# A change to a kernel

A Trainium2 kernel in raw Bass. Each change is traced through the code before it is run; then its result is given, and at the end why.

## The inputs

The reference program's inputs, by name, type and shape:

~~~text
x: float32 [4, 512, 512]
ctx_2048: float32 [4, 1024, 512]
mask_BxS2_bf1: bool [4, 1024]
L0_xattn_ln1_w: float32 [512]
L0_xattn_ln1_b: float32 [512]
L0_xattn_ln2_w: float32 [512]
L0_xattn_ln2_b: float32 [512]
L0_xattn_maa_x: float32 [512]
L0_xattn_maa_w1: float32 [512, 160]
L0_xattn_maa_w2: float32 [5, 32, 512]
L0_xattn_maa_stack: float32 [5, 512]
L0_xattn_time_decay: float32 [512]
L0_xattn_decay_w1: float32 [512, 64]
L0_xattn_decay_w2: float32 [64, 512]
L0_xattn_faaaa: float32 [32, 16]
L0_xattn_Wr: float32 [512, 512]
L0_xattn_Wk: float32 [512, 512]
L0_xattn_Wv: float32 [512, 512]
L0_xattn_Wg: float32 [512, 512]
L0_xattn_Wo: float32 [512, 512]
L0_xattn_gn_w: float32 [512]
L0_xattn_gn_b: float32 [512]
L0_xattn_ffn_maa_k: float32 [512]
L0_xattn_ffn_maa_r: float32 [512]
L0_xattn_ffn_Wk: float32 [512, 512]
L0_xattn_ffn_Wr: float32 [512, 512]
L0_xattn_ffn_Wv: float32 [512, 512]
L1_xattn_Wq: float32 [512, 512]
L1_xattn_Wk: float32 [512, 512]
L1_xattn_Wv: float32 [512, 512]
L1_xattn_Wo: float32 [512, 512]
L1_xattn_ln_gamma: float32 [512]
L1_xattn_ln_beta: float32 [512]
L1_xattn_gate: float32 [1]
~~~

## The kernel

This version passes the check below. Parts that the changes do not touch are left out, as marked.

~~~python
from contextlib import ExitStack
import numpy as np
import concourse.bass as bass
from concourse import mybir
F32 = mybir.dt.float32
F32R = mybir.dt.float32r
U8 = mybir.dt.uint8
ALU = mybir.AluOpType
ACT = mybir.ActivationFunctionType
AX = mybir.AxisListType
P = 128
B = 4
L = 512
E = 512
ET = E // P
S2 = 1024
H0, D0 = 32, 16
HT = P // D0
H1, D1 = 16, 32
G = H1 * D1 // P
GH = P // D1
KT = S2 // P
MIX, DEC = 32, 64
# ... lines 24 to 31 left out
QUAD = 32
# ... lines 33 to 43 left out
C_HSUM = C_BONUS + P
# ... lines 45 to 51 left out
def shape_constants():
# ... lines 53 to 63 left out
    for n in range(ND):
        for h in range(HT):
            c[key_head == h, C_ROW + n * QUAD + n * HT + h] = 1.0
# ... lines 67 to 69 left out
    c[:, C_ONE + G:C_ONE + D1] = 1.0
    for g in range(G):
        c[:, C_ONE + g * D1 + g] = 1.0
        for j in range(GH):
            c[D1 * j + g, C_ABC + g * P + D1 * j:C_ABC + g * P + D1 * (j + 1)] = 1.0
    return c
class Count:
    def __init__(self, *stages):
        self.per, self.first = 0, {}
        for name, n in stages:
            self.first[name] = self.per
            self.per += n
    def __call__(self, b, name, i=0):
        return b * self.per + self.first[name] + i + 1
MIXES = [("decay", 1), ("receptance", 3), ("key", 0), ("gate", 4), ("value", 2)]
PAIR = 2
NPAIR = D0 // PAIR
NU = ET * NPAIR
def time_mix(nc, ctx, a, x2_dram):
    def sb(name, shape, dt=F32):
        return ctx.enter_context(nc.sbuf_tensor(name, shape, dt))
    def sem(name):
        return ctx.enter_context(nc.semaphore(name))
# ... lines 93 to 99 left out
    WEIGHTS = [("receptance", "Wr"), ("key", "Wk"), ("gate", "Wg"), ("value", "Wv"), ("wo", "Wo"),
               ("ffn_k", "fWk"), ("ffn_r", "fWr"), ("ffn_v", "fWv")]
    W = {n: sb(f"w_{n}", [P, ET, E]) for n, _ in WEIGHTS}
# ... lines 103 to 105 left out
    sq = sb("sq", [P, ET, L])
# ... lines 107 to 120 left out
    kv = sq[:].rearrange("p (u i) l -> p u i l", u=2)
# ... lines 122 to 127 left out
    bank = ctx.enter_context(nc.psum_tensor("bank", [P, 8, L], F32))
# ... lines 129 to 140 left out
    squared = sem("squared")
# ... lines 142 to 178 left out
    squares = Count(("norm1", ET), ("head", ET), ("norm2", ET))
    inversions = Count(("norm1", 1), ("head", 1), ("norm2", 1))
    norms = Count(("norm1", ET), ("norm2", ET))
    MEAN, VAR, HIDDEN, DECAY_IN, HEAD_VAR = 0, 1, 2, 0, 4
    MIX_BANK, OUT_BANK = 4, 6
# ... lines 184 to 190 left out
    def _(sp):
# ... lines 192 to 195 left out
        def load_state(b):
            for to, name in ((s0, "s0"), (prev, "prev")):
                sp.dma_start(to[:], a[name][bass.ds(b, 1)].rearrange("o p t d -> (o p) t d")).then_inc(state_loaded, 16)
        load_x(0)
        load_state(0)
        for q in range(4):
            src = a["maa_w2"].rearrange("(i r) n -> r i n", r=MIX)
            rows = slice(MIX * q, MIX * (q + 1))
            sp.dma_start(r_sb[rows, :, :], src[:, 0:4, :]).then_inc(maa2_loaded, 16)
            sp.dma_start(k_sb[rows, 0, :], src[:, 4, :]).then_inc(maa2_loaded, 16)
# ... lines 206 to 208 left out
        for name, src in WEIGHTS:
            sp.dma_start(W[name][:], a[src].rearrange("(t p) n -> p t n", p=P)).then_inc(consts_loaded, 16)
        def stack_hidden(b):
            sp.wait_ge(hid_split, b + 1)
            for i in range(4):
                rows = slice(MIX * i, MIX * (i + 1))
                for q in range(4):
                    sp.dma_start(hid_stack[i][MIX * q:MIX * (q + 1), :].bitcast(F32),
                                 (hid_hi, hid_lo)[q % 2][rows, :].bitcast(F32)).then_inc(hid_stacked, 16)
# ... lines 218 to 231 left out
    def _(pool):
        with pool.Fori(0, B) as b:
            for u in range(NU):
                m = u // NPAIR
                pool.wait_ge(st_first, b * NU + u + 1)
                pool.wait_ge(st_ready, b * NU + u + 1)
                if u < 2:
                    pool.wait_ge(bank_filled, fills(b, "value", ET - 1))
                else:
                    pool.wait_ge(rs_used, b * NU + u - 1)
# ... lines 242 to 244 left out
    def _(act):
        act.dma_start(xa[:], a["consts"][:, C_PICK:C_IDENT]).then_inc(pick_loaded, 16)
        act.wait_ge(pick_loaded, 16)
        act.activation(pick[:], xa[:], ACT.Copy).then_inc(pick_ready, 1)
        act.wait_ge(maa2_loaded, 16 * 8)
        act.activation(w_maa2[:, 0:4, :], r_sb[:], ACT.Copy).then_inc(maa2_rounded, 1)
        act.activation(w_maa2[:, 4, :], k_sb[:, 0, :], ACT.Copy).then_inc(maa2_rounded, 1)
        act.wait_ge(vec_loaded, 16)
        def norm(b, q, row):
            for t in range(ET):
                act.wait_ge(dve_read, dve_reads(b, f"mean{q}", t))
                act.activation(sq[:, t, :], xc[:, t, :], ACT.Square).then_inc(squared, 1)
            if q == 1:
                act.wait_ge(state_loaded, b * 32 + 32)
            act.activation(xn[:, :, 0:1], prev[:, :, row:row + 1], ACT.Copy).then_inc(first_ready, 1)
# ... lines 260 to 265 left out
        with act.Fori(0, B) as b:
# ... lines 267 to 270 left out
            act.activation(hid_hi, hid[:], ACT.Copy).then_inc(hid_rounded, 1)
# ... lines 272 to 274 left out
            act.activation(hid_stack[4][0:MIX, :], hide, ACT.Copy).then_inc(hid_rounded, 1)
            act.activation(hid_stack[4][2 * MIX:3 * MIX, :], hide, ACT.Copy).then_inc(hid_rounded, 1)
            act.wait_ge(bank_filled, fills(b, "decay_in"))
            act.activation(dec, bank[0:DEC, DECAY_IN, :], ACT.Tanh).then_inc(act_read, 1)
            for m in range(ET):
                act.wait_ge(bank_filled, fills(b, "receptance", m))
                act.activation(r_sb[:, m, :], bank[:, m, :], ACT.Copy).then_inc(act_read, 1)
# ... lines 282 to 287 left out
            for m in range(ET):
                act.wait_ge(bank_filled, fills(b, "key", m))
                act.activation(k_sb[:, m, :], bank[:, m, :], ACT.Copy).then_inc(act_read, 1)
# ... lines 291 to 293 left out
            for m in range(ET):
                act.wait_ge(bank_filled, fills(b, "value", m))
                act.activation(xc[:, m, :], bank[:, m, :], ACT.Copy)
                act.activation(v_hi[:, m, :], bank[:, m, :], ACT.Copy).then_inc(act_read, 1)
            for u in range(NU):
                m, c = u // NPAIR, (u % NPAIR) * PAIR
                if u >= 2:
                    act.wait_ge(rs_ready, b * NU + u - 1)
                act.activation(st[:, u % 2, :, 0:1], s0[:, m, c:c + PAIR].unsqueeze(2), ACT.Copy).then_inc(st_first, 1)
            for m in range(ET):
                act.wait_ge(dve_read, dve_reads(b, "head_mean", m))
                act.activation(sq[:, m, :], xc[:, m, :], ACT.Square).then_inc(squared, 1)
# ... lines 306 to 316 left out
            for m in range(ET):
                act.wait_ge(act_read, act_reads(b, "ffn_k", m))
                act.activation(k_sb[:, m, :], k_sb[:, m, :], ACT.Square).then_inc(kk_ready, 1)
# ... lines 320 to 323 left out
    def _(dve):
        dve.wait_ge(vec_loaded, 16)
        dve.wait_ge(maa2_rounded, 2)
        half = slice(2 * MIX, 4 * MIX)
        dve.tensor_tensor(w_maa2[half, 0:4, :], r_sb[half, :, :], w_maa2[half, 0:4, :].bitcast(F32),
                          ALU.subtract).then_inc(maa2_ready, 1)
        dve.tensor_tensor(w_maa2[half, 4, :], k_sb[half, 0, :], w_maa2[half, 4, :].bitcast(F32),
                          ALU.subtract).then_inc(maa2_ready, 1)
        def norm(b, q, src):
            dve.wait_ge(bank_filled, fills(b, f"mean{q}"))
            for t in range(ET):
                dve.tensor_tensor(xc[:, t, :], src[:, t, :], bank[:, MEAN, :], ALU.subtract).then_inc(dve_read, 1)
            dve.wait_ge(act_read, act_reads(b, f"var{q}"))
            dve.reciprocal(rstd[:], rstd[:]).then_inc(inverted, 1)
# ... lines 338 to 341 left out
            for t in range(ET):
                dve.wait_ge(xn_ready, norms(b, f"norm{q}", t))
                dve.tensor_tensor(sx[:, t, :], xn[:, t, 0:L], xn[:, t, 1:L + 1], ALU.subtract).then_inc(shifted, 1)
        def kv_pair(b, u):
            m = u // NPAIR
            dve.wait_ge(spread, b * NU + u + 1)
            if u >= 2:
                dve.wait_ge(st_ready, b * NU + u - 1)
# ... lines 350 to 352 left out
        def attention_tile(b, m):
            dve.wait_ge(rs_used, b * NU + NPAIR * (m + 1))
            dve.tensor_tensor(xc[:, m, :], xc[:, m, :], bank[:, OUT_BANK + m % 2, :], ALU.add).then_inc(att_ready, 1)
        with dve.Fori(0, B) as b:
            norm(b, 1, xin)
            for t in range(ET):
                dve.wait_ge(shifted, norms(b, "norm1", t))
                dve.scalar_tensor_tensor(out=sq[:, t, :], in0=sx[:, t, :], scalar=v("maa_x", t),
                                         in1=xn[:, t, 1:L + 1], op0=ALU.mult, op1=ALU.add).then_inc(lora_in, 1)
            dve.wait_ge(hid_rounded, b * 3 + 1)
            dve.tensor_tensor(hid_lo, hid[:], hid_hi.bitcast(F32), ALU.subtract).then_inc(hid_split, 1)
            dve.wait_ge(hid_rounded, b * 3 + 3)
            for q in (1, 3):
                dve.tensor_tensor(hid_stack[4][MIX * q:MIX * (q + 1), :], hide, hid_stack[4][0:MIX, :].bitcast(F32),
                                  ALU.subtract).then_inc(hide_stacked, 1)
            last_use = [("decay_in", 0)] + [(name, ET - 1) for name, _ in MIXES[1:]]
            for s, (name, i) in enumerate(MIXES):
                to = mixed[s % 2]
                if s >= 2:
                    dve.wait_ge(bank_filled, fills(b, *last_use[s - 2]))
                for t in range(ET):
                    dve.wait_ge(mix_filled, b * 5 * ET + s * ET + t + 1)
                    dve.scalar_tensor_tensor(out=to[:, t, :], in0=bank[:, MIX_BANK + t, :], scalar=v(f"maa{i}", t),
                                             in1=sx[:, t, :], op0=ALU.add, op1=ALU.mult).then_inc(mix_read, 1)
                dve.wait_ge(mix_read, b * 5 * ET + s * ET + ET)
                dve.tensor_tensor(to, to, xn[:, :, 1:L + 1], ALU.add).then_inc(mixed_ready, 1)
            for m in range(ET):
                dve.wait_ge(act_read, act_reads(b, "key", m))
                dve.scalar_tensor_tensor(out=sq[:, m, :], in0=r_sb[:, m, :], scalar=v("faaaa", m),
                                         in1=k_sb[:, m, :], op0=ALU.mult, op1=ALU.mult).then_inc(bonus_in, 1)
            for m in range(ET):
                dve.wait_ge(act_read, act_reads(b, "gate", m))
                dve.scalar_tensor_tensor(out=g_sb[:, m, :], in0=g_sb[:, m, :], scalar=1.0, in1=bank[:, m, :],
                                         op0=ALU.add, op1=ALU.mult).then_inc(dve_read, 1)
            for m in range(ET):
                dve.wait_ge(act_read, act_reads(b, "value", m))
                dve.tensor_tensor(v_lo[:, m, :], bank[:, m, :], v_hi[:, m, :].bitcast(F32),
                                  ALU.subtract).then_inc(dve_read, 1)
# ... lines 391 to 395 left out
            for u in range(NU):
                m, c = u // NPAIR, (u % NPAIR) * PAIR
                if u + 1 < NU:
                    kv_pair(b, u + 1)
                dve.wait_ge(kv_ready, b * NU + u + 1)
                if u >= 2:
                    dve.wait_ge(rs_ready, b * NU + u - 1)
                for i in range(PAIR):
                    scan = dve.tensor_tensor_scan(st[:, u % 2, i, 1:L + 1], w_sb[:, m, :], kv[:, u % 2, i, :],
                                                  s0[:, m, c + i:c + i + 1], ALU.mult, ALU.add)
# ... lines 406 to 409 left out
            for m in range(ET):
                dve.wait_ge(bank_filled, fills(b, "head_mean", m))
                dve.tensor_tensor(xc[:, m, :], xc[:, m, :], bank[:, m, :], ALU.subtract).then_inc(dve_read, 1)
            dve.wait_ge(act_read, act_reads(b, "head_var"))
            dve.reciprocal(rstd[0:H0, :], rstd[0:H0, :]).then_inc(inverted, 1)
# ... lines 415 to 421 left out
            for m in range(ET):
                dve.wait_ge(bank_filled, fills(b, "wo", m))
                dve.tensor_tensor(x[:, m, :], xin[:, m, :], bank[:, m, :], ALU.add).then_inc(dve_read, 1)
            norm(b, 2, x)
            dve.wait_ge(shifted, norms(b, "norm2", ET - 1))
            for s, name in enumerate(["ffn_maa_k", "ffn_maa_r"]):
                for t in range(ET):
                    ins = dve.scalar_tensor_tensor(out=mixed[s][:, t, :], in0=sx[:, t, :], scalar=v(name, t),
                                                   in1=xn[:, t, 1:L + 1], op0=ALU.mult, op1=ALU.add)
                ins.then_inc(mixed_ready, 1)
            for m in range(ET):
                dve.wait_ge(bank_filled, fills(b, "ffn_v", m))
                dve.scalar_tensor_tensor(out=w_sb[:, m, :], in0=r_sb[:, m, :], scalar=1.0, in1=bank[:, m, :],
                                         op0=ALU.add, op1=ALU.mult).then_inc(dve_read, 1)
            for m in range(ET):
                dve.wait_ge(dve_read, dve_reads(b, "ffn_v", m))
                dve.scalar_tensor_tensor(out=x[:, m, :], in0=w_sb[:, m, :], scalar=0.5, in1=x[:, m, :],
                                         op0=ALU.mult, op1=ALU.add).then_inc(x2_ready, 1)
    @block.tensor
    def _(pe):
        def rows(to, pairs):
            for n, (lhsT, rhs) in enumerate(pairs):
                ins = pe.matmul(to, lhsT, rhs, start=(n == 0), stop=(n == len(pairs) - 1))
            return ins
        def project(m, weight, src):
            return rows(bank[:, m, :], [(weight[:, t, m * P:(m + 1) * P], src[:, t, :]) for t in range(ET)])
        def norm(b, q, src):
            mean = con[:, C_MEAN:C_MEAN + P]
            rows(bank[:, MEAN, :], [(mean, src[:, t, :]) for t in range(ET)]).then_inc(bank_filled, 1)
            for t in range(ET):
                pe.wait_ge(squared, squares(b, f"norm{q}", t))
                ins = pe.matmul(bank[:, VAR, :], mean, sq[:, t, :], start=(t == 0), stop=(t == ET - 1))
            ins.then_inc(bank_filled, 1)
# ... lines 455 to 461 left out
        def sum_pair(b, u):
            m, c = u // NPAIR, (u % NPAIR) * PAIR
            if u % NPAIR == 0 and m >= 2:
                pe.wait_ge(att_ready, b * ET + m - 1)
            pe.wait_ge(rs_ready, b * NU + u + 1)
            for i in range(PAIR):
                q, n = (c + i) % 4, (c + i) // 4
                ins = pe.matmul(bank[QUAD * q:QUAD * (q + 1), OUT_BANK + m % 2, :],
                                con[:, C_ROW + n * QUAD:C_ROW + (n + 1) * QUAD], rs[:, u % 2, i, :],
                                start=(n == 0), stop=(n == ND - 1))
            ins.then_inc(rs_used, 1)
# ... lines 473 to 475 left out
        with pe.Fori(0, B) as b:
            pe.wait_ge(x_loaded, b * 16 + 16)
            norm(b, 1, xin)
            for n, cols in enumerate((slice(0, P), slice(P, 5 * MIX))):
                for t in range(ET):
                    pe.wait_ge(lora_in, b * ET + t + 1)
                    ins = pe.matmul(bank[0:cols.stop - cols.start, HIDDEN + n, :], w_maa1[:, t, cols], sq[:, t, :],
                                    start=(t == 0), stop=(t == ET - 1))
                ins.then_inc(bank_filled, 1)
# ... lines 485 to 489 left out
            rows(bank[0:DEC, DECAY_IN, :],
# ... lines 491 to 494 left out
            for m in range(ET):
                project(m, W["receptance"], mixed[1]).then_inc(bank_filled, 1)
            for m in range(ET):
                pe.wait_ge(act_read, act_reads(b, "receptance", m))
                rows(bank[:, m, :], [(w_dec2[:, m * P:(m + 1) * P], dec)]).then_inc(bank_filled, 1)
            low_rank(b, 3)
            pe.wait_ge(mixed_ready, b * N_MIXED + 3)
            for m in range(ET):
                pe.wait_ge(act_read, act_reads(b, "decay", m))
                project(m, W["key"], mixed[0]).then_inc(bank_filled, 1)
            low_rank(b, 4)
            pe.wait_ge(mixed_ready, b * N_MIXED + 4)
            for m in range(ET):
                pe.wait_ge(act_read, act_reads(b, "key", m))
                project(m, W["gate"], mixed[1]).then_inc(bank_filled, 1)
            pe.wait_ge(mixed_ready, b * N_MIXED + 5)
            for m in range(ET):
                pe.wait_ge(dve_read, dve_reads(b, "gate", m))
                project(m, W["value"], mixed[0]).then_inc(bank_filled, 1)
            for m in range(ET):
                pe.wait_ge(bonus_in, b * ET + m + 1)
                pe.wait_ge(dve_read, dve_reads(b, "value", m))
                rows(bank[:, m, :], [(con[:, C_BONUS:C_BONUS + P], sq[:, m, :])]).then_inc(bank_filled, 1)
            pe.wait_ge(dve_read, dve_reads(b, "bonus", ET - 1))
            for u in range(NU):
                m, c = u // NPAIR, (u % NPAIR) * PAIR
                if u >= 3:
                    pe.wait_ge(kv_ready, b * NU + u - 2)
                for i in range(PAIR):
# ... lines 524 to 533 stand in the diff
                rows(bank[:, m, :], [(con[:, C_HEAD:C_HEAD + P], xc[:, m, :])]).then_inc(bank_filled, 1)
            for m in range(ET):
                pe.wait_ge(squared, squares(b, "head", m))
                ins = pe.matmul(bank[0:H0, HEAD_VAR, :], con[:, C_HSUM + m * H0:C_HSUM + (m + 1) * H0], sq[:, m, :],
                                start=(m == 0), stop=(m == ET - 1))
            ins.then_inc(bank_filled, 1)
            pe.wait_ge(inverted, inversions(b, "head"))
            for m in range(ET):
                rows(bank[:, m, :], [(con[:, C_HBC + m * P:C_HBC + (m + 1) * P], rstd[:])]).then_inc(bank_filled, 1)
            pe.wait_ge(gated, b * ET + ET)
            for m in range(ET):
                project(m, W["wo"], xc).then_inc(bank_filled, 1)
# ... lines 546 to 548 left out
            for m in range(ET):
                project(m, W["ffn_k"], mixed[0]).then_inc(bank_filled, 1)
            pe.wait_ge(mixed_ready, b * N_MIXED + 7)
            for m in range(ET):
                pe.wait_ge(act_read, act_reads(b, "ffn_k", m))
                project(m, W["ffn_r"], mixed[1]).then_inc(bank_filled, 1)
            pe.wait_ge(kk_ready, b * ET + ET)
            for m in range(ET):
# ... lines 557 to 567 stand in the diff
    def sem(name):
        return ctx.enter_context(nc.semaphore(name))
    vec = sb("vec2", [P, NV])
    ident = sb("ident", [P, P])
    mean_w = sb("mean_w", [P, P])
    one = sb("one", [P, G * D1])
    spread_w = sb("spread_w", [P, G * P])
# ... lines 575 to 581 stand in the diff
    mask8 = sb("mask8", [1, S2], U8)
    maskf = sb("maskf", [1, S2], F32R)
    vals = sb("vals", [P, KT, E])
    k_hi = sb("k_hi", [P, S2], F32R)
    k_lo = sb("k_lo", [P, S2], F32R)
    q_hi = sb("q_hi", [P, L], F32R)
    q_lo = sb("q_lo", [P, L], F32R)
# ... lines 589 to 601 stand in the diff
    c_loaded = sem("c_loaded")
    xq_loaded = sem("xq_loaded")
    xr_loaded = sem("xr_loaded")
    mask_loaded = sem("mask_loaded")
    mask_made = sem("mask_made")
    mask_placed = sem("mask_placed")
    gate_ready = sem("gate_ready")
    mean_filled = sem("mean_filled")
    var_filled = sem("var_filled")
    kq_filled = sem("kq_filled")
    scores_filled = sem("scores_filled")
    max_turned = sem("max_turned")
    values_filled = sem("values_filled")
    sum_spread = sem("sum_spread")
    out_filled = sem("out_filled")
    centred = sem("centred2")
    squared = sem("squared2")
    sd_ready = sem("sd_ready")
    inverted = sem("inverted2")
    scaled = sem("scaled2")
# ... lines 622 to 628 stand in the diff
    max_taken = sem("max_taken")
    max_placed = sem("max_placed")
    values_read = sem("values_read")
    scored = sem("scored")
# ... lines 633 to 638 stand in the diff
    out_stored = sem("out_stored")
    N_CONST = 16 * 9
# ... lines 641 to 646 stand in the diff
        return vec[:, i:i + 1]
    def tile_half(x, t, h):
        return x[:, t, h * L:(h + 1) * L]
    @block.sync
    def _(sp):
        def load(b):
            sp.dma_start(c[:], a["ctxT"][bass.ds(b, 1)].rearrange("o p t l -> (o p) t l")).then_inc(c_loaded, 16)
            sp.dma_start(mask8[:], a["mask"][bass.ds(b, 1)]).then_inc(mask_loaded, 16)
            sp.dma_start(xq[:], x2_dram[bass.ds(b, 1)].rearrange("o p t l -> (o p) t l")).then_inc(xq_loaded, 16)
        def load_residual(b):
            sp.dma_start(xr[:], x2_dram[bass.ds(b, 1)].rearrange("o p t l -> (o p) t l")).then_inc(xr_loaded, 16)
        load(0)
        sp.dma_start(vec[:], a["vecs"]).then_inc(consts_loaded, 16)
        sp.dma_start(mean_w[:], a["consts"][:, C_MEAN:C_MEAN + P]).then_inc(consts_loaded, 16)
        for n in W:
            sp.dma_start(W[n][:], a[n].rearrange("(t p) n -> p t n", p=P)).then_inc(consts_loaded, 16)
        sp.dma_start(ident[:], a["consts"][:, C_IDENT:C_IDENT + P]).then_inc(consts_loaded, 16)
        sp.dma_start(one[:], a["consts"][:, C_ONE:C_ABC]).then_inc(consts_loaded, 16)
# ... lines 665 to 671 stand in the diff
                    for n, part in enumerate(parts):
                        sp.dma_start(to[QUAD * n:QUAD * (n + 1), g % 2, j, :].bitcast(F32),
                                     part[rows, :].bitcast(F32)).then_inc(placed, 16)
            if g < 2:
                sp.wait_ge(mask_made, b + 1)
                for j in range(GH):
                    sp.dma_start(ka[MASK_ROW:MASK_ROW + 1, g, j, :].bitcast(F32),
                                 maskf[:].bitcast(F32)).then_inc(mask_placed, 16)
        def place_max(b, g):
            sp.wait_ge(max_taken, b * G + g + 1)
# ... lines 682 to 730 stand in the diff
                act.activation(rstd[:, h, :], bank[:, h, :], ACT.Sqrt, bias=vec[:, V_EPS:V_EPS + 1]).then_inc(sd_ready, 1)
        def affine(b):
            for h in range(HALF):
                for t in range(ET):
# ... lines 735 to 759 stand in the diff
        def group_out(b, g):
            act.wait_ge(pv_done, b * N_STEP + g * KT + KT)
# ... lines 762 to 788 stand in the diff
    @block.vector
    def _(dve):
        def centre(b):
            dve.wait_ge(mask_loaded, b * 16 + 16)
            dve.tensor_scalar(maskf[:], mask8[:], 1.0, -MASKED, ALU.subtract, ALU.mult).then_inc(mask_made, 1)
            for h in range(HALF):
                dve.wait_ge(mean_filled, b * HALF + h + 1)
                for t in range(ET):
                    dve.tensor_tensor(tile_half(c, t, h), tile_half(c, t, h), bank[:, h, :],
                                      ALU.subtract).then_inc(centred, 1)
        def scale(b):
            for h in range(HALF):
                dve.wait_ge(sd_ready, b * HALF + h + 1)
                dve.reciprocal(rstd[:, h, :], rstd[:, h, :]).then_inc(inverted, 1)
                dve.wait_ge(inverted, b * HALF + h + 1)
# ... lines 804 to 838 stand in the diff
                dve.tensor_tensor(o[:, g, :], o[:, g, :], bank[:, EXP + g, :], ALU.mult).then_inc(o_normed, 1)
            dve.wait_ge(xr_loaded, b * 16 + 16)
            for m in range(ET):
                dve.wait_ge(out_filled, b * ET + m + 1)
# ... lines 843 to 854 stand in the diff
    @block.tensor
    def _(pe):
        def rows(to, pairs):
            for n, (lhsT, rhs) in enumerate(pairs):
                ins = pe.matmul(to, lhsT, rhs, start=(n == 0), stop=(n == len(pairs) - 1))
            return ins
        def means(b):
# ... lines 862 to 898 stand in the diff
        def value_rows(b, i):
            if i >= 4:
# ... lines 901 to 912 stand in the diff
                n = 2 * (g * KT + kt) + u
                if n >= 2:
                    pe.wait_ge(exp_done, b * N_EXP + n - 1)
                for j in (2 * u, 2 * u + 1):
                    ins = pe.matmul(bank[:, EXP + 2 * (n % 2) + j % 2, :], ka[:, g % 2, j, kt * P:(kt + 1) * P],
                                    qa[:, g % 2, j, :], start=True, stop=True)
                ins.then_inc(scored, 1)
        def attend(b, step):
            g, kt = step // KT, step % KT
            pe.wait_ge(exp_done, b * N_EXP + 2 * step + 2)
# ... lines 923 to 961 stand in the diff
                    pe.wait_ge(values_read, (b + 1) * KT + g + 1)
                rows(bank[:, EXP + g, :], [(spread_w[:, g * P:(g + 1) * P], ssum[:])]).then_inc(sum_spread, 1)
            pe.wait_ge(o_normed, b * G + G)
            for m in range(ET):
                rows(bank[:, EXP + m, :], [(W["Wo2"][:, t, m * P:(m + 1) * P], o[:, t, :])
# ... lines 967 to 982 stand in the diff
def build(nc, a, out_dram):
    x2_dram = nc.dram_tensor("x2_dram", [B, P, ET, L], F32, kind="Internal").ap()
    with ExitStack() as ctx:
        time_mix(nc, ctx, a, x2_dram)
    with ExitStack() as ctx:
        cross_attention(nc, ctx, a, x2_dram, out_dram)
def kernel(**inputs):
# ... lines 990 to 997 left out
    rows = [i[t0 + n] for n in ("ln1_w", "ln1_b", "ln2_w", "ln2_b", "maa_x")]
    rows += list(i[t0 + "maa_stack"])
    rows += [i[t0 + "time_decay"], i[t0 + "faaaa"].reshape(E)]
    rows += [i[t0 + "gn_w"][VALUE_ORDER], i[t0 + "gn_b"][VALUE_ORDER]]
    rows += [i[t0 + n] for n in ("ffn_maa_k", "ffn_maa_r")]
    rows += [i[t1 + "ln_gamma"], i[t1 + "ln_beta"]]
    vecs = np.stack(rows).reshape(len(rows), ET, P).transpose(2, 0, 1).reshape(P, len(rows) * ET)
    vecs = np.concatenate([vecs, np.full((P, 1), EPS, np.float32), np.broadcast_to(i[t1 + "gate"], (P, 1))], 1)
    arrays = {
# ... lines 1007 to 1013 left out
        "Wq2": i[t1 + "Wq"].T, "Wk2": i[t1 + "Wk"].T, "Wv2": i[t1 + "Wv"].T, "Wo2": i[t1 + "Wo"].T,
# ... lines 1015 to 1023 left out
~~~

## The check

Each version is built for the chip and then run in the instruction-level simulator with its race detector on. The run must end, and the outputs must be finite and agree with the reference within bounds. A version can fail by a data race, a semaphore race, a deadlock, NaN or inf, wrong values, a read of memory that it has not written, or a refusal by the build. The simulator fills memory that was never written with NaN and refuses most reads of bytes that still belong to an earlier tile.

## Change 1, to the kernel above

~~~diff
--- before.py
+++ after.py
@@ -524,10 +524,10 @@
                     to_d = pick[:, (c + i) * P:(c + i + 1) * P]
                     ins = rows(bank[:, PAIR * (u % 3) + i, :], [(to_d, v_hi[:, m, :]), (to_d, v_lo[:, m, :])])
                 ins.then_inc(spread, 1)
-                if u >= 2:
-                    sum_pair(b, u - 2)
-            sum_pair(b, NU - 2)
-            sum_pair(b, NU - 1)
+                if u >= 3:
+                    sum_pair(b, u - 3)
+            for u in range(NU - 3, NU):
+                sum_pair(b, u)
             pe.wait_ge(kv_ready, b * NU + NU)
             for m in range(ET):
                 pe.wait_ge(att_ready, b * ET + m + 1)
@@ -557,11 +557,20 @@
                 pe.wait_ge(act_read, act_reads(b, "ffn_r", m))
                 project(m, W["ffn_v"], k_sb).then_inc(bank_filled, 1)
             pe.wait_ge(dve_read, dve_reads(b, "ffn_v", ET - 1))
-MAX_ROW, MASK_ROW = 3 * QUAD, 3 * QUAD + 1
+MASK_ROW, MAX_ROW = 3 * QUAD, 3 * QUAD + 1
 HALF = S2 // L
 NS = HALF * GH * ET
 NPT = 3
 N_STEP = G * KT
+SCORE_KT = 4
+FILL_KT = 5
+SUM_KT = 2
+def score_slots(kt):
+    n = NS // (KT - SCORE_KT)
+    return range(n * (kt - SCORE_KT), n * (kt - SCORE_KT + 1)) if kt >= SCORE_KT else range(0)
+def fill_slots(g, kt):
+    return [kt - FILL_KT] if g + 2 < G and FILL_KT <= kt < FILL_KT + 3 else []
+FIRST_SCORES = [range(NS * i // (KT // 2), NS * (i + 1) // (KT // 2)) for i in range(KT // 2)]
 def cross_attention(nc, ctx, a, x2_dram, out_dram):
     def sb(name, shape, dt=F32):
         return ctx.enter_context(nc.sbuf_tensor(name, shape, dt))
@@ -575,7 +584,7 @@
     W = {n: sb(f"w2_{n}", [P, ET, E]) for n in ["Wk2", "Wq2", "Wv2", "Wo2"]}
     tg = sb("tg", [P, 1])
     c = sb("ctx_rows", [P, ET, S2])
-    sq = sb("sq2", [P, ET, S2])
+    sq = sb("sq2", [P, ET, L])
     xq = sb("xq", [P, ET, L])
     xr = sb("xr", [P, ET, L])
     rstd = sb("rstd2", [P, HALF, L])
@@ -589,13 +598,14 @@
     ka = sb("ka", [P, 2, GH, S2], F32R)
     qa = sb("qa", [P, 2, GH, L], F32R)
     pt = sb("pt", [P, NPT, GH, L])
+    acc = sb("acc", [P, GH, L])
     mx = sb("mx", [P, HALF, GH * ET])
     mxx = sb("mxx", [P, GH * ET])
     mt = sb("mt", [GH * ET, P], F32R)
     ssum = sb("ssum", [P, L])
     o = sb("o", [P, G, L])
     bank = ctx.enter_context(nc.psum_tensor("bank2", [P, 8, L], F32))
-    EXP, OUT, SUM = 2, 6, 7
+    EXP, OUT, KQ = 2, 6, 7
     consts_loaded = sem("consts_loaded2")
     rows_zeroed = sem("rows_zeroed")
     rows_set = sem("rows_set")
@@ -622,7 +632,6 @@
     normed = sem("normed2")
     kq_high = sem("kq_high")
     kq_low = sem("kq_low")
-    max_row_clear = sem("max_row_clear")
     placed = sem("placed")
     scores_read = sem("scores_read")
     max_ready = sem("max_ready")
@@ -633,6 +642,9 @@
     exp_done = sem("exp_done")
     pv_done = sem("pv_done")
     o_read = sem("o_read")
+    added = sem("added")
+    summed = sem("summed")
+    sum_kept = sem("sum_kept")
     sum_inverted = sem("sum_inverted")
     o_normed = sem("o_normed")
     out_done = sem("out_done")
@@ -641,6 +653,7 @@
     N_PLACED = 16 * 6 * GH
     N_MASK = 16 * GH
     N_EXP = 2 * N_STEP
+    N_ADD = KT - 1
     block = ctx.enter_context(nc.Block())
     def v(name, t):
         i = VECS.index(name) * ET + t
@@ -665,7 +678,10 @@
         sp.dma_start(spread_w[:], a["consts"][:, C_ABC:NC_]).then_inc(consts_loaded, 16)
         load_residual(0)
         def place_group(b, g):
-            sp.wait_ge(kq_low, (b * G + g) * 3 + 3)
+            if g == 0:
+                sp.wait_ge(kq_low, b * G * 3 + 3)
+            if g >= 2:
+                sp.wait_ge(scored, b * N_EXP + 2 * KT * (g - 1))
             for j in range(GH):
                 rows = slice(QUAD * j, QUAD * (j + 1))
                 for to, parts in ((qa, (q_hi, q_hi, q_lo)), (ka, (k_hi, k_lo, k_hi))):
@@ -682,49 +698,54 @@
             sp.dma_start(qa[MAX_ROW:MAX_ROW + 1, g % 2, :, :].bitcast(F32).rearrange("o j (q l) -> o (j q) l", l=P),
                          mt[:].bitcast(F32)).then_inc(max_placed, 16)
         def batch(b, prepare):
-            for g in range(1, G):
-                place_group(b, g)
-                if g == G - 1 and prepare:
+            for g in range(G):
+                place_max(b, g)
+                if g + 1 < G:
+                    place_group(b, g + 1)
+                if g == 2 and prepare:
                     load(b + 1)
-                place_max(b, g)
             if prepare:
                 place_group(b + 1, 0)
             sp.wait_ge(out_done, b * ET + ET)
             sp.dma_start(out_dram[bass.ds(b, 1)].rearrange("o p t l -> (o p) t l"), xr[:]).then_inc(out_stored, 16)
             if prepare:
-                place_max(b + 1, 0)
                 sp.wait_ge(out_stored, b * 16 + 16)
                 load_residual(b + 1)
         sp.wait_ge(rows_set, 2)
         place_group(0, 0)
-        place_max(0, 0)
         with sp.Fori(0, B - 1) as b:
             batch(b, True)
         batch(B - 1, False)
         sp.wait_ge(out_stored, 16 * B)
     @block.gpsimd
     def _(pool):
-        last = slice(MAX_ROW, P)
+        last = slice(MASK_ROW, P)
         pool.memset(ka[last, :, :, :].bitcast(F32), 0.0).then_inc(rows_zeroed, 1)
         pool.memset(qa[last, :, :, :].bitcast(F32), 0.0).then_inc(rows_zeroed, 1)
         pool.wait_ge(rows_zeroed, 2)
-        pool.memset(ka[MAX_ROW:MASK_ROW + 1, :, :, :].bitcast(F32), -1.0).then_inc(rows_set, 1)
-        pool.memset(qa[MAX_ROW:MASK_ROW + 1, :, :, :].bitcast(F32), 1.0).then_inc(rows_set, 1)
-        pool.wait_ge(rows_set, 2)
+        pool.memset(ka[MASK_ROW:MAX_ROW + 1, :, :, :].bitcast(F32), -1.0).then_inc(rows_set, 1)
+        pool.memset(qa[MASK_ROW:MAX_ROW + 1, :, :, :].bitcast(F32), 1.0).then_inc(rows_set, 1)
         with pool.Fori(0, B) as b:
             for g in range(G):
-                pool.wait_ge(kq_filled, (b * G + g) * 3 + 3)
-                row = qa[MAX_ROW:MAX_ROW + 1, g % 2, :, :]
-                pool.tensor_tensor(row, row.bitcast(F32), row.bitcast(F32), ALU.subtract).then_inc(max_row_clear, 1)
+                for kt in range(1, KT):
+                    step = g * KT + kt
+                    if kt == 1 and g >= 1:
+                        pool.wait_ge(summed, b * G + g)
+                    if kt >= 2:
+                        pool.wait_ge(added, (b * G + g) * N_ADD + kt - 1)
+                    pool.wait_ge(exp_done, b * N_EXP + 2 * step + 2)
+                    before = pt[:, (step - 1) % NPT, :, :] if kt == 1 else acc[:]
+                    pool.tensor_tensor(acc[:], before, pt[:, step % NPT, :, :], ALU.add).then_inc(added, 1)
     @block.scalar
     def _(act):
         act.wait_ge(consts_loaded, N_CONST)
         act.activation(tg[:], vec[:, V_GATE:V_GATE + 1], ACT.Tanh).then_inc(gate_ready, 1)
-        def squares(b):
-            for h in range(HALF):
-                for t in range(ET):
-                    act.wait_ge(centred, b * HALF * ET + h * ET + t + 1)
-                    act.activation(tile_half(sq, t, h), tile_half(c, t, h), ACT.Square).then_inc(squared, 1)
+        def squares(b, h):
+            if h == 1:
+                act.wait_ge(var_filled, b * HALF + 1)
+            for t in range(ET):
+                act.wait_ge(centred, b * HALF * ET + h * ET + t + 1)
+                act.activation(sq[:, t, :], tile_half(c, t, h), ACT.Square).then_inc(squared, 1)
         def deviations(b):
             for h in range(HALF):
                 act.wait_ge(var_filled, b * HALF + h + 1)
@@ -735,25 +756,33 @@
                     act.wait_ge(scaled, b * HALF * ET + h * ET + t + 1)
                     act.activation(tile_half(c, t, h), tile_half(c, t, h), ACT.Identity, scale=v("ln_gamma", t),
                                    bias=v("ln_beta", t)).then_inc(normed, 1)
-        def keys_queries(b, g):
+        def high_part(b, g, i, first=False):
             n = (b * G + g) * 3
-            if g >= 1:
+            if i == 0 and not first:
                 act.wait_ge(placed, (b * G + g) * N_PLACED)
-            for h in range(HALF):
-                act.wait_ge(kq_filled, n + h + 1)
-                act.activation(k_hi[:, h * L:(h + 1) * L], bank[:, h, :], ACT.Copy).then_inc(kq_high, 1)
-            act.wait_ge(kq_filled, n + 3)
-            act.activation(q_hi[:], bank[:, 0, :], ACT.Copy).then_inc(kq_high, 1)
-        def values(b):
-            for i in range(KT):
-                act.wait_ge(values_filled, b * KT + i + 1)
-                act.activation(vals[:, i, :], bank[:, EXP + i % 4, :], ACT.Copy).then_inc(values_read, 1)
+            act.wait_ge(kq_filled, n + i + 1)
+            to = q_hi[:] if i == 2 else k_hi[:, i * L:(i + 1) * L]
+            act.activation(to, bank[:, KQ, :], ACT.Copy).then_inc(kq_high, 1)
+        def values(b, i):
+            act.wait_ge(values_filled, b * KT + i + 1)
+            act.activation(vals[:, i, :], bank[:, EXP + i % 4, :], ACT.Copy).then_inc(values_read, 1)
+        def prepare_first(b, first=False):
+            for i in range(KT // 2):
+                if i < 3:
+                    high_part(b, 0, i, first)
+                values(b, i)
+            for i in range(KT // 2):
+                values(b, KT // 2 + i)
+                if i < 3:
+                    high_part(b, 1, i)
         def exponentials(b, step):
             for u in range(2):
                 n = 2 * step + u
                 act.wait_ge(scored, b * N_EXP + n + 1)
                 if u == 0 and step >= NPT:
                     act.wait_ge(pv_done, b * N_STEP + step - NPT + 1)
+                    g, kt = (step - NPT) // KT, (step - NPT) % KT
+                    act.wait_ge(added, (b * G + g) * N_ADD + max(kt, 1))
                 e = EXP + 2 * (n % 2)
                 act.activation(pt[:, step % NPT, 2 * u:2 * u + 2, :], bank[:, e:e + 2, :], ACT.Exp,
                                scale=SCALE).then_inc(exp_done, 1)
@@ -762,27 +791,28 @@
             act.activation(o[:, g, :], bank[:, OUT, :], ACT.Copy).then_inc(o_read, 1)
         def batch(b, prepare):
             for g in range(G):
-                if g + 1 < G:
-                    keys_queries(b, g + 1)
-                if g >= 1:
-                    group_out(b, g - 1)
                 for kt in range(KT):
                     exponentials(b, g * KT + kt)
+                    if kt == 0 and g >= 1:
+                        group_out(b, g - 1)
+                    for i in fill_slots(g, kt):
+                        high_part(b, g + 2, i)
                     if g == G - 1 and prepare:
                         if kt == 0:
-                            squares(b + 1)
-                        if kt == 3:
+                            squares(b + 1, 0)
+                        if kt == 2:
+                            squares(b + 1, 1)
+                        if kt == 4:
                             deviations(b + 1)
             group_out(b, G - 1)
             if prepare:
                 affine(b + 1)
-                keys_queries(b + 1, 0)
-                values(b + 1)
-        squares(0)
+                prepare_first(b + 1)
+        squares(0, 0)
+        squares(0, 1)
         deviations(0)
         affine(0)
-        keys_queries(0, 0)
-        values(0)
+        prepare_first(0, True)
         with act.Fori(0, B - 1) as b:
             batch(b, True)
         batch(B - 1, False)
@@ -804,35 +834,59 @@
                 for t in range(ET):
                     dve.tensor_tensor(tile_half(c, t, h), tile_half(c, t, h), rstd[:, h, :],
                                       ALU.mult).then_inc(scaled, 1)
-        def keys_queries(b, g):
-            n = (b * G + g) * 3
-            for h in range(HALF):
-                dve.wait_ge(kq_high, n + h + 1)
-                s = slice(h * L, (h + 1) * L)
-                dve.tensor_tensor(k_lo[:, s], bank[:, h, :], k_hi[:, s].bitcast(F32), ALU.subtract).then_inc(kq_low, 1)
-            dve.wait_ge(kq_high, n + 3)
-            dve.tensor_tensor(q_lo[:], bank[:, 0, :], q_hi[:].bitcast(F32), ALU.subtract).then_inc(kq_low, 1)
+        def low_part(b, g, i):
+            dve.wait_ge(kq_high, (b * G + g) * 3 + i + 1)
+            s = slice(i * L, (i + 1) * L)
+            to, high = (q_lo[:], q_hi[:]) if i == 2 else (k_lo[:, s], k_hi[:, s])
+            dve.tensor_tensor(to, bank[:, KQ, :], high.bitcast(F32), ALU.subtract).then_inc(kq_low, 1)
+        def maximum(b, g, i):
+            dve.wait_ge(scores_filled, (b * G + g) * NS + i + 1)
+            n = i // HALF
+            dve.reduce_max(mx[:, i % HALF, n:n + 1], bank[:, (i + 1) % 2, :], AX.X).then_inc(scores_read, 1)
         def maxima(b, g):
             gi = b * G + g
-            for i in range(NS):
-                dve.wait_ge(scores_filled, gi * NS + i + 1)
-                n = i // HALF
-                dve.reduce_max(mx[:, i % HALF, n:n + 1], bank[:, (i + 1) % 2, :], AX.X).then_inc(scores_read, 1)
             dve.wait_ge(scores_read, gi * NS + NS)
             dve.tensor_tensor(mxx[:], mx[:, 0, :], mx[:, 1, :], ALU.max).then_inc(max_ready, 1)
             dve.wait_ge(max_turned, gi + 1)
+            if g + 1 < G:
+                dve.wait_ge(kq_low, gi * 3 + 6)
             dve.tensor_copy(mt[:], bank[0:GH * ET, 1, 0:P]).then_inc(max_taken, 1)
+        def keep_sum(b, g):
+            dve.wait_ge(summed, b * G + g + 1)
+            if g == 0:
+                dve.tensor_copy(ssum[:], bank[:, KQ, :]).then_inc(sum_kept, 1)
+            else:
+                dve.wait_ge(sum_kept, b * G + g)
+                dve.tensor_tensor(ssum[:], ssum[:], bank[:, KQ, :], ALU.add).then_inc(sum_kept, 1)
+        def first_maxima(b):
+            for n, slots in enumerate(FIRST_SCORES):
+                if n < 3:
+                    low_part(b, 1, n)
+                for i in slots:
+                    maximum(b, 0, i)
+            maxima(b, 0)
         def batch(b, prepare):
-            for g in range(1, G):
-                keys_queries(b, g)
-                maxima(b, g)
+            for g in range(G):
+                if g == G - 1 and prepare:
+                    dve.wait_ge(mask_placed, b * 2 * N_MASK + 2 * N_MASK)
+                    centre(b + 1)
+                for kt in range(KT):
+                    if g + 1 < G:
+                        for i in score_slots(kt):
+                            maximum(b, g + 1, i)
+                    for i in fill_slots(g, kt):
+                        low_part(b, g + 2, i)
+                    if kt == SUM_KT and g >= 1:
+                        keep_sum(b, g - 1)
+                if g + 1 < G:
+                    maxima(b, g + 1)
             if prepare:
-                dve.wait_ge(mask_placed, b * 2 * N_MASK + 2 * N_MASK)
-                centre(b + 1)
                 scale(b + 1)
-                keys_queries(b + 1, 0)
-            dve.wait_ge(pv_done, b * N_STEP + N_STEP)
-            dve.reciprocal(ssum[:], bank[:, SUM, :]).then_inc(sum_inverted, 1)
+                for i in range(3):
+                    low_part(b + 1, 0, i)
+            keep_sum(b, G - 1)
+            dve.wait_ge(sum_kept, b * G + G)
+            dve.reciprocal(ssum[:], ssum[:]).then_inc(sum_inverted, 1)
             for g in range(G):
                 dve.wait_ge(sum_spread, b * G + g + 1)
                 dve.wait_ge(o_read, b * G + g + 1)
@@ -843,12 +897,13 @@
                 dve.scalar_tensor_tensor(out=xr[:, m, :], in0=bank[:, EXP + m, :], scalar=tg[:, 0:1],
                                          in1=xr[:, m, :], op0=ALU.mult, op1=ALU.add).then_inc(out_done, 1)
             if prepare:
-                maxima(b + 1, 0)
+                first_maxima(b + 1)
         centre(0)
         scale(0)
-        keys_queries(0, 0)
+        for i in range(3):
+            low_part(0, 0, i)
         dve.wait_ge(gate_ready, 1)
-        maxima(0, 0)
+        first_maxima(0)
         with dve.Fori(0, B - 1) as b:
             batch(b, True)
         batch(B - 1, False)
@@ -862,37 +917,33 @@
             pe.wait_ge(c_loaded, b * 16 + 16)
             for h in range(HALF):
                 rows(bank[:, h, :], [(mean_w[:], tile_half(c, t, h)) for t in range(ET)]).then_inc(mean_filled, 1)
-        def variances(b):
-            for h in range(HALF):
-                for t in range(ET):
-                    if t == 0:
-                        pe.wait_ge(centred, b * HALF * ET + h * ET + ET)
-                    pe.wait_ge(squared, b * HALF * ET + h * ET + t + 1)
-                    ins = pe.matmul(bank[:, h, :], mean_w[:], tile_half(sq, t, h), start=(t == 0), stop=(t == ET - 1))
-                ins.then_inc(var_filled, 1)
-        def keys_queries(b, g):
-            gi, col = b * G + g, slice(g * P, (g + 1) * P)
-            for h in range(HALF):
-                if g >= 1 and h == 1:
-                    pe.wait_ge(max_taken, gi)
-                rows(bank[:, h, :], [(W["Wk2"][:, t, col], tile_half(c, t, h)) for t in range(ET)]).then_inc(kq_filled, 1)
-            pe.wait_ge(kq_low, gi * 3 + 1)
-            rows(bank[:, 0, :], [(W["Wq2"][:, t, col], xq[:, t, :]) for t in range(ET)]).then_inc(kq_filled, 1)
+        def variance(b, h):
+            pe.wait_ge(centred, b * HALF * ET + h * ET + ET)
+            for t in range(ET):
+                pe.wait_ge(squared, b * HALF * ET + h * ET + t + 1)
+                ins = pe.matmul(bank[:, h, :], mean_w[:], sq[:, t, :], start=(t == 0), stop=(t == ET - 1))
+            ins.then_inc(var_filled, 1)
+        def fill(b, g, i):
+            if i >= 1 or g == 1:
+                pe.wait_ge(kq_low, (b * G + g) * 3 + i)
+            weight, src = (W["Wq2"], xq) if i == 2 else (W["Wk2"], c)
+            s = slice(0, L) if i == 2 else slice(i * L, (i + 1) * L)
+            rows(bank[:, KQ, :], [(weight[:, t, g * P:(g + 1) * P], src[:, t, s]) for t in range(ET)]
+                 ).then_inc(kq_filled, 1)
         def scores(b, g, i):
             gi = b * G + g
             if i == 0:
                 pe.wait_ge(placed, gi * N_PLACED + N_PLACED)
-                pe.wait_ge(max_row_clear, gi + 1)
                 if g < 2:
                     pe.wait_ge(mask_placed, b * 2 * N_MASK + (g + 1) * N_MASK)
-            if i < 2:
-                pe.wait_ge(kq_low, gi * 3 + 2 + i)
-            else:
+                if g >= 1:
+                    pe.wait_ge(max_taken, gi)
+            if i >= 2:
                 pe.wait_ge(scores_read, gi * NS + i - 1)
             n, h = i // HALF, i % HALF
             j, qt = n // ET, n % ET
-            pe.matmul(bank[:, (i + 1) % 2, :], qa[:, g % 2, j, qt * P:(qt + 1) * P],
-                      ka[:, g % 2, j, h * L:(h + 1) * L], start=True, stop=True).then_inc(scores_filled, 1)
+            pe.matmul(bank[:, (i + 1) % 2, :], qa[0:MASK_ROW + 1, g % 2, j, qt * P:(qt + 1) * P],
+                      ka[0:MASK_ROW + 1, g % 2, j, h * L:(h + 1) * L], start=True, stop=True).then_inc(scores_filled, 1)
         def turn_maxima(b, g):
             pe.wait_ge(max_ready, b * G + g + 1)
             pe.transpose(bank[0:GH * ET, 1, 0:P], mxx[:], ident[:]).then_inc(max_turned, 1)
@@ -901,12 +952,20 @@
                 pe.wait_ge(values_read, b * KT + i - 3)
             rows(bank[:, EXP + i % 4, :], [(c[:, t, i * P:(i + 1) * P], W["Wv2"][:, t, :])
                                            for t in range(ET)]).then_inc(values_filled, 1)
-        def values_and_scores(b):
-            for i in range(KT // 2, KT):
+        def first_half(b):
+            pe.wait_ge(normed, b * HALF * ET + HALF * ET)
+            pe.wait_ge(xq_loaded, b * 16 + 16)
+            for i in range(KT // 2):
+                if i < 3:
+                    fill(b, 0, i)
                 value_rows(b, i)
-                n = NS // (KT // 2)
-                for s in range(n * (i - KT // 2), n * (i - KT // 2 + 1)):
-                    scores(b, 0, s)
+        def second_half(b):
+            for n, slots in enumerate(FIRST_SCORES):
+                value_rows(b, KT // 2 + n)
+                if n < 3:
+                    fill(b, 1, n)
+                for i in slots:
+                    scores(b, 0, i)
             turn_maxima(b, 0)
         def scores_again(b, g, kt):
             for u in range(2):
@@ -923,39 +982,51 @@
             if kt == 0 and g >= 1:
                 pe.wait_ge(o_read, b * G + g)
             for j in range(GH):
-                pe.matmul(bank[D1 * j:D1 * (j + 1), OUT, :], vals[:, kt, g * P + D1 * j:g * P + D1 * (j + 1)],
-                          pt[:, step % NPT, j, :], start=(kt == 0), stop=(kt == KT - 1))
+                ins = pe.matmul(bank[D1 * j:D1 * (j + 1), OUT, :], vals[:, kt, g * P + D1 * j:g * P + D1 * (j + 1)],
+                                pt[:, step % NPT, j, :], start=(kt == 0), stop=(kt == KT - 1))
+            ins.then_inc(pv_done, 1)
+        def sum_group(b, g):
+            pe.wait_ge(added, (b * G + g) * N_ADD + N_ADD)
             for j in range(GH):
-                ins = pe.matmul(bank[D1 * j:D1 * (j + 1), SUM, :], one[:, g * D1:(g + 1) * D1],
-                                pt[:, step % NPT, j, :], start=(step == 0), stop=(step == N_STEP - 1))
-            ins.then_inc(pv_done, 1)
+                ins = pe.matmul(bank[D1 * j:D1 * (j + 1), KQ, :], one[:, g * D1:(g + 1) * D1], acc[:, j, :],
+                                start=True, stop=True)
+            ins.then_inc(summed, 1)
         def batch(b, prepare):
             pe.wait_ge(values_read, b * KT + KT)
             for g in range(G):
-                if g + 1 < G:
-                    keys_queries(b, g + 1)
                 pe.wait_ge(max_placed, (b * G + g) * 16 + 16)
                 for kt in range(KT):
                     scores_again(b, g, kt)
-                    if g + 1 < G and kt >= 2:
-                        for i in range(NS * (kt - 2) // (KT - 2), NS * (kt - 1) // (KT - 2)):
+                    if g + 1 < G:
+                        for i in score_slots(kt):
                             scores(b, g + 1, i)
+                    for i in fill_slots(g, kt):
+                        if i == 0 and g == 0:
+                            pe.wait_ge(kq_low, b * G * 3 + 6)
+                        elif i == 0:
+                            pe.wait_ge(sum_kept, b * G + g)
+                        fill(b, g + 2, i)
                     if g * KT + kt >= 1:
                         attend(b, g * KT + kt - 1)
-                    if g == G - 1 and prepare and kt == 2:
-                        variances(b + 1)
+                    if kt == SUM_KT and g >= 1:
+                        if g + 1 < G:
+                            pe.wait_ge(kq_low, (b * G + g + 1) * 3 + 3)
+                        else:
+                            pe.wait_ge(sum_kept, b * G + g - 1)
+                        sum_group(b, g - 1)
+                    if g == G - 1 and prepare and kt in (1, 3):
+                        variance(b + 1, kt // 2)
                 if g + 1 < G:
                     turn_maxima(b, g + 1)
                 if g == G - 2 and prepare:
                     pe.wait_ge(max_taken, b * G + G)
                     means(b + 1)
             attend(b, N_STEP - 1)
+            pe.wait_ge(sum_kept, b * G + G - 1)
             if prepare:
-                pe.wait_ge(normed, (b + 1) * HALF * ET + HALF * ET)
-                pe.wait_ge(xq_loaded, (b + 1) * 16 + 16)
-                keys_queries(b + 1, 0)
-                for i in range(KT // 2):
-                    value_rows(b + 1, i)
+                first_half(b + 1)
+                pe.wait_ge(kq_low, (b + 1) * G * 3 + 3)
+            sum_group(b, G - 1)
             pe.wait_ge(sum_inverted, b + 1)
             for g in range(G):
                 if prepare:
@@ -967,16 +1038,13 @@
                                            for t in range(ET)]).then_inc(out_filled, 1)
             pe.wait_ge(out_done, b * ET + ET)
             if prepare:
-                values_and_scores(b + 1)
+                second_half(b + 1)
         pe.wait_ge(consts_loaded, N_CONST)
         means(0)
-        variances(0)
-        pe.wait_ge(normed, HALF * ET)
-        pe.wait_ge(xq_loaded, 16)
-        keys_queries(0, 0)
-        for i in range(KT // 2):
-            value_rows(0, i)
-        values_and_scores(0)
+        variance(0, 0)
+        variance(0, 1)
+        first_half(0)
+        second_half(0)
         with pe.Fori(0, B - 1) as b:
             batch(b, True)
         batch(B - 1, False)
~~~

### Trace

1. Hunks, in the diff's order.
- `sum_pair` lags three pairs, not two (banks 6 and 7, `rs`, `rs_used`).
- `MASK_ROW` becomes 96, `MAX_ROW` 97; slot helpers appear.
- `sq2` halves; `acc` is new; bank 7 becomes KQ (key/query fills and group sums).
- `max_row_clear` goes; `added`, `summed`, `sum_kept` come.
- SP reorders `place_group`, `place_max`, `load`. Pool adds `pt` into `acc`.
- ACT, DVE and PE interleave fills, scores, variances and sums. Score matmuls read rows 0:97.

2. Lag in time_mix: can the loop lock? PE iteration u waits `kv_ready` u-2 (pair u-3), then sums pair u-3, which needs `rs_ready` u-2. Pool pair u needs `rs_used` u-1, so pairs to u-2 summed. DVE at u asks for spread of pair u+1, which lies behind sum u-3. That sum needs scan u-3, issued long before. For u=10: sum 7, scan 7, `rs_used` for pairs to 5, all behind. `attention_tile(0)` needs pair 7, summed at PE iteration 10, whose spread needs only the kv of pair 7. `sum_pair(16)` needs `att_ready` 1 at PE iteration 19. The placement of `attention_tile` in the DVE loop is left out; sites that worked with sum 16 at iteration 18 still precede it. The tail sums 29, 30, 31. No cycle in the printed lines.

3. Space and operands. `sq2` drops from 4·1024·4 = 16 KiB to 8 KiB; `acc` is 4·512·4 = 8 KiB. Net zero. Pool touches only SBUF (`acc`, `pt`), as the Trainium skill's PSUM rule needs. Score operands start at partition 0 with K=97. Memsets start at 96. `place_max` reaches partition 97 by DMA only.

4. Rows. ka 96 holds -1, then the mask; qa 96 holds 1; ka 97 holds -1; qa 97 gets the maximum. Does the max scan read a stale qa 97? `qa[0:MASK_ROW + 1` ends at 96, which also makes the removed clearing unnecessary. SP's `wait_ge(rows_set, 2)` orders the memsets before the placements.

5. `place_group(b,1)` has no wait of its own for `kq_low`. It follows `place_max(b,0)`, which waits `max_taken`; DVE takes that maximum after `dve.wait_ge(kq_low, gi * 3 + 6)`, group 1 complete. With g=2: `max_taken` of group 1 covers count 9, and `scored` 16 frees slot 0. Group 3: count 12, `scored` 32 frees slot 1. For (b+1,0), `kq_low` comes from a fill issued after every `scores_again(b)`; the skill's TensorE page says matmuls complete in program order. Ordered.

6. `k_hi` and its fellows rewritten: `high_part` with i=0 waits `placed` at (b·4+g)·384, all 24 DMAs of each earlier group. Group g's own DMAs cannot start before its `kq_low`, so no other increment can meet that count. The DMA page's warning about shared semaphores does not bite here.

7. Bank 7, owner by owner.
- Batch start: fill(0,0..2), each later i waiting `kq_low` i; fill(1,0) waits 3.
- g=0, kt=5: `kq_low` 6 before fill(2,0).
- g=1, kt=2: `kq_low` 9 before sum 0; kt=5: `sum_kept` 1 before fill(3,0).
- g=2, kt=2: `kq_low` 12 before sum 1.
- g=3, kt=2: `sum_kept` 2 before sum 2.
- Tail: `sum_kept` 3, fill(b+1,0), `kq_low` +3, sum 3, then `sum_inverted` before fill(b+1,1).

ACT's read precedes DVE's through `kq_high`, so two engines never meet there.

8. Banks 0 and 1. `scores(g,0)` waits `max_taken` gi; i≥2 waits `scores_read` i-1. The transpose into bank 1 follows `max_ready`, after 32 reads. `means(b+1)` waits `max_taken` b·4+4. Variance h waits all centring of half h. `scores(b+1,0)` follows `normed`, hence the ACT square roots that read these banks.

9. `sq` has one half. `squares(b,1)` waits `var_filled` b·2+1. `squares(b+1,0)` follows `deviations(b)`, which waited for both variances. Order at g=3: ACT kt=0 squares 0, PE kt=1 variance 0, ACT kt=2 squares 1, PE kt=3 variance 1, ACT kt=4 deviations. DVE centres at the head of g=3 after `means`, and `load(b+1)` precedes `place_max(b,3)`. `load` overwrites `c` and `xq` only after `max_taken` of group 2, so after `kq_low` 12, the last fill. No cycle.

10. `pt` and `acc`. For kt=1 Pool reads slots of steps 0 and 1 after `exp_done` 4. ACT step 3 reuses slot 0: `pv_done` 1 and `added` max(0,1)=1. Step 8 reuses step 5: `added` 5. Step 11 reuses step 8: `added` 7+1, which needs `summed` 1. PE issues sum 0 at kt=2 after `scores_again(10)` and `attend(9)`, needing only `exp_done` to step 9; so step 11 is not in that chain. Later adds wait `added` kt-1, which covers the Q7 core skew too. The first `acc` write of batch b+1 carries no `summed` wait; `exp_done` there depends on PE `scored`, issued after sum 3. Steps 0 to 2 of a new batch are ordered the same way, since sum 3 waited `added` 28.

11. Values of the sums. `one` for g has ones in column g, and for g=0 in columns 4 to 31 also. Copy at g=0, add at 1, 2, 3: row 32j+g holds its group's sum, the remaining rows sum 0. Each matmul owns one 32-partition quadrant, so `start=True` clears only its own bits. `keep_sum` waits `sum_kept` before its read-modify-write, and the reciprocal waits all four. No zero is inverted.

12. EXP banks and tail order. `value_rows` 0 to 3 follow `attend(31)`, which waited the last `exp_done`. `sum_spread` waits `values_read`; `second_half` follows `out_done`. DVE does `low_part(b+1,0)` then `keep_sum(3)`, PE fills then sums: the same order. In `second_half`, PE does value, fill, scores; ACT value, high part; DVE low part, maxima. ACT's high part needs group 0 placed, which SP issued before it waits on `out_done`. `mt` is rewritten only after PE saw `max_placed` of the prior group.

13. Weighing: every examined chain closes. The riskiest new access is bank 7, shared by fills and sums, closed by `pe.wait_ge(sum_kept, b * G + g)` and `pe.wait_ge(kq_low, (b * G + g + 1) * 3 + 3)`. The next is `place_group(b,1)`, closed by the `kq_low` wait before `max_taken`. The forecast is a pass, with residual risk in left-out lines.

Verdict before the run: it passes the check (chance of passing: 88 in 100).

### Result

The version passed the check.

## Why change 1 passed

A near version failed with a data race:

~~~text
PsumBankConflict: PSUM bank conflict (core 0): PE WRITE(bank2) and the earlier DVE READ(bank2) both use PSUM bank 7, partitions 0-31, and nothing orders them: the earlier instruction is DVE instruction #852 and engine PE is only synchronized with DVE instructions through #851.
Prior Instruction I-3756 : DVE TensorTensor wait:S[kq_high]>=3 out=[dt.float32r@q_lo_set:[[512, 128], [1, 512]]] in=[dt.float32@bank2_set+3584:[[4096, 128], [1, 512]], dt.float32@q_hi_set:[[512, 128], [1, 512]]] op=AluOpType.subtract  update:S[kq_low]++1
[cut]
~~~

From that version to this one:

~~~diff
--- before.py
+++ after.py
@@ -925,5 +925,5 @@
             ins.then_inc(var_filled, 1)
         def fill(b, g, i):
-            if i >= 1:
+            if i >= 1 or g == 1:
                 pe.wait_ge(kq_low, (b * G + g) * 3 + i)
             weight, src = (W["Wq2"], xq) if i == 2 else (W["Wk2"], c)
~~~

Bank 7 (`KQ`) now takes every key and query fill and every group sum, one after another, so each refill must wait until DVE has read the last one. The easiest place to break is the first fill of group 1. Its index i is 0, so a guard on `i >= 1` alone skips it. `if i >= 1 or g == 1:` makes it wait for `kq_low` 3 in batch 0, the query's low part of group 0.

The near version has only `if i >= 1:`. Its message names the unprotected read: DVE's subtract into `q_lo`, behind `kq_high` 3, reading bank 7. PE had last waited for `kq_low` 2, before `fill(0, 0, 2)`, which fits "only synchronized with DVE instructions through #851" against #852. The write is likely the first matmul of `fill(0, 1, 0)`; the message gives no operands for it. Later batches have `pe.wait_ge(kq_low, (b + 1) * G * 3 + 3)` before the last `sum_group`, so the gap is likely in batch 0 alone (not run).

The rule is the message's: a PE write and a DVE read of one bank and quadrant need an order. The Trainium skill's PSUM page agrees, treating same bank and quadrant as a collision.

On a chip. No chip run of this version is shown, and a pass in the simulator leaves that open.

The trace in hindsight. The forecast was right. Step 7 decided it: walking bank 7 owner by owner, it recorded "fill(1,0) waits 3", the very wait that the near version lacks. Step 13 names other bank 7 waits as the closing lines, but these stand before later refills and sums; no run shown tests whether each is needed.

The recounted values agree: `kq_low` 6, 9 and 12, `sum_kept` 1, 2 and 3, 384 per placed group, `added` 8 for step 11 and 28 before the last sum.

Step 2 rested partly on left-out lines, the place of `attention_tile` in the DVE loop. The pass settles that doubt for the simulator, as it does the interleaved order in step 12.

To carry over. When one PSUM bank is made to serve a chain of fills, check the first fill of each next group against the last read of the group before it, and do so in the first batch, where waits in the steady loop have not yet run.
